# A change to a kernel

A Trainium2 kernel in raw Bass. Each change is traced through the code before it is run; then its result is given, and at the end why.

## The inputs

From the reference program:

~~~python
kernel_name = 'mk_decoder_preln_d4_seqx_r8_bf7e20'
~~~

The reference program's inputs, by name, type and shape:

~~~text
x: float32 [32, 56, 128]
ctx_768: float32 [32, 1500, 96]
mask_BxS_bf1: bool [32, 56]
mask_BxS2_bf1: bool [32, 1500]
L0_attn_sin: float32 [512, 8]
L0_attn_cos: float32 [512, 8]
L0_attn_decay: float32 [16, 2, 1]
L0_attn_Wq: float32 [128, 128]
L0_attn_Wv: float32 [128, 128]
L0_attn_Wo: float32 [128, 128]
L0_attn_Wg: float32 [128, 128]
L0_attn_ln_g: float32 [128]
L0_attn_ln_b: float32 [128]
L0_xattn_Wq: float32 [128, 128]
L0_xattn_Wk: float32 [96, 128]
L0_xattn_Wv: float32 [96, 128]
L0_xattn_W_film_in: float32 [128, 256]
L0_xattn_b_film_in: float32 [256]
L0_xattn_W_film_out: float32 [128, 256]
L0_xattn_b_film_out: float32 [256]
L0_xattn_g_norm_in: float32 [128]
L0_xattn_b_norm_in: float32 [128]
L0_xattn_g_norm_out: float32 [128]
L0_xattn_b_norm_out: float32 [128]
L0_xattn_g_ffn: float32 [128]
L0_xattn_b_ffn: float32 [128]
L0_xattn_W1: float32 [128, 512]
L0_xattn_b1: float32 [512]
L0_xattn_W2: float32 [512, 128]
L0_xattn_b2: float32 [128]
L0_xattn_log_dt: float32 [128]
L0_xattn_A_re: float32 [128, 64]
L0_xattn_A_im: float32 [128, 64]
L0_xattn_C_re: float32 [128, 64]
L0_xattn_C_im: float32 [128, 64]
L0_xattn_D_skip: float32 [128]
L0_xattn_mod_gate: float32 []
L0_ffn_Wfc_s: float32 [128, 512]
L0_ffn_bfc_s: float32 [512]
L0_ffn_Wproj_s: float32 [512, 128]
L0_ffn_bproj_s: float32 [128]
L0_ffn_Wr: float32 [128, 8]
L0_ffn_Wfc: float32 [8, 128, 512]
L0_ffn_bfc: float32 [8, 512]
L0_ffn_Wproj: float32 [8, 512, 128]
L0_ffn_bproj: float32 [8, 128]
L1_attn_g_ln: float32 [128]
L1_attn_Wq: float32 [128, 128]
L1_attn_Wkv: float32 [128, 256]
L1_attn_Wo: float32 [128, 128]
L1_xattn_Wq: float32 [128, 128]
L1_xattn_Wk: float32 [128, 96]
L1_xattn_Wv: float32 [128, 96]
L1_xattn_Wo: float32 [128, 128]
L1_xattn_bo: float32 [128]
L1_ffn_Wr: float32 [128, 8]
L1_ffn_br: float32 [8]
L1_ffn_W1: float32 [8, 128, 512]
L1_ffn_b1: float32 [8, 512]
L1_ffn_W2: float32 [8, 512, 128]
L1_ffn_b2: float32 [8, 128]
L2_attn_Wq: float32 [128, 128]
L2_attn_Wk: float32 [128, 128]
L2_attn_Wv: float32 [128, 128]
L2_attn_Wf1: float32 [128, 16]
L2_attn_Wf2: float32 [16, 128]
L2_attn_Wbeta: float32 [128, 8]
L2_attn_Wog1: float32 [128, 16]
L2_attn_Wog2: float32 [16, 128]
L2_attn_norm_w: float32 [128]
L2_attn_Wo: float32 [128, 128]
L2_xattn_Wq: float32 [128, 128]
L2_xattn_bq: float32 [128]
L2_xattn_Wkv: float32 [256, 96]
L2_xattn_bkv: float32 [256]
L2_xattn_Wo: float32 [128, 128]
L2_xattn_bo: float32 [128]
L2_ffn_in_proj_w: float32 [4, 384, 128]
L2_ffn_in_proj_b: float32 [4, 384]
L2_ffn_out_proj_w: float32 [4, 128, 128]
L2_ffn_out_proj_b: float32 [4, 128]
L2_ffn_ln1_w: float32 [4, 128]
L2_ffn_ln1_b: float32 [4, 128]
L2_ffn_lin1_w: float32 [4, 512, 128]
L2_ffn_lin1_b: float32 [4, 512]
L2_ffn_lin2_w: float32 [4, 128, 512]
L2_ffn_lin2_b: float32 [4, 128]
L2_ffn_ln2_w: float32 [4, 128]
L2_ffn_ln2_b: float32 [4, 128]
L2_ffn_gate_w: float32 [4, 128]
L2_ffn_gate_b: float32 [4]
L3_attn_wq: float32 [128, 128]
L3_attn_wk: float32 [128, 128]
L3_attn_wv: float32 [128, 128]
L3_attn_wproj: float32 [128, 128]
L3_attn_g_rms: float32 [8]
L3_xattn_Wq: float32 [128, 128]
L3_xattn_bq: float32 [128]
L3_xattn_Wk: float32 [96, 128]
L3_xattn_bk: float32 [128]
L3_xattn_Wv: float32 [96, 128]
L3_xattn_bv: float32 [128]
L3_ffn_CB: float32 [128, 128]
L3_ffn_SCB: float32 [128]
L3_ffn_bias: float32 [128]
~~~

## The kernel

This version passes the check below. Parts that the changes do not touch are left out, as marked.

~~~python
from contextlib import ExitStack, contextmanager
import concourse.bass as bass
from concourse import mybir
ALU = mybir.AluOpType
ACT = mybir.ActivationFunctionType
AX = mybir.AxisListType
F32 = mybir.dt.float32
U8 = mybir.dt.uint8
I32 = mybir.dt.int32
D = 128
NB = 32
S = 56
# ... lines 13 to 18 left out
HPT = 2
GRP = HEADS // HPT
R = HPT * S
NK = 1500
DC = 96
KT = 12
KW = NK // KT
DA = DC + 1
FF = 512
FC = FF // D
NEG = -1.0e30
TAKEN = -3.0e38
# ... lines 31 to 37 left out
class Core:
    def __init__(self, nc, st, dram):
        self.nc, self.dram = nc, dram
# ... lines 41 to 50 left out
        self.ps = st.enter_context(nc.psum_tensor("ps", [D, 8, 512], F32))
# ... lines 52 to 55 left out
    def sb(self, st, name, shape, dt=F32):
        self.uid += 1
        return st.enter_context(self.nc.sbuf_tensor(f"{name}_{self.uid}", shape, dt))
# ... lines 59 to 68 left out
class Chain:
    def __init__(self, eng, sem):
        self.eng, self.sem, self.n = eng, sem, 0
    def __call__(self, ins):
        self.n += 1
        ins.then_inc(self.sem, 1)
        self.eng.wait_ge(self.sem, self.n)
    def restart(self):
        self.eng.sem_clear(self.sem)
        self.n = 0
# ... lines 79 to 97 left out
def layer_norm(k, src, dst, gain=None, shift=None, square=None):
# ... lines 99 to 143 left out
def project(pe, k, first_bank, weight, src, ready, start=True, stop=True):
# ... lines 145 to 148 left out
def load_into(k, st, sp, loaded, pairs):
    for dst, src in pairs:
        sp.dma_start(dst, src).then_inc(loaded, 16)
def add_projection(k, weight, src, bias=None):
# ... lines 153 to 167 left out
def retention(k):
    nc = k.nc
    q, state, gate, v, lamb = k.w[0], k.w[1], k.w[2], k.w[3], k.w[4]
    with ExitStack() as st:
# ... lines 172 to 174 left out
        with signals(nc, *names) as (loaded, q_ready, v_ready, g_ready, q_moved, v_moved, g_moved, own_s), \
# ... lines 176 to 189 left out
            def _(act):
                for c in range(NCH):
                    act.wait_ge(q_ready, c + 1)
                    act.copy(q[:, ch(c)], k.bank(c)).then_inc(q_moved, 1)
                for c in range(NCH):
                    act.wait_ge(v_ready, c + 1)
                    act.copy(v[:, ch(c)], k.bank(4 + c)).then_inc(v_moved, 1)
# ... lines 197 to 219 left out
def over_pairs(eng, body, n=NB):
    body(0, 0, 0)
    body(0, 1, 1)
    with eng.Fori(1, n // 2 - 1) as i:
        body(i, 0, i * 2)
        body(i, 1, i * 2 + 1)
    body(n // 2 - 1, 0, n - 2)
    body(n // 2 - 1, 1, n - 1)
def since(b, back):
    return not isinstance(b, int) or b >= back
def more(b):
    return not isinstance(b, int) or b + 1 < NB
def over_quads(eng, body, n=NB):
# ... lines 233 to 241 left out
def self_attention(k, qf, kf, vsrc, wv, of, causal=None, bias=None, plus_one=False):
    nc = k.nc
    SP = 64
    NG2 = GRP // 2
    HO = HD + 1
    with ExitStack() as st:
# ... lines 248 to 250 left out
        mx = k.sb(st, "row_max", [R, 2, GRP])
# ... lines 252 to 257 left out
        with signals(nc, *names) as (zeroed, q_spread, v_staged, scores_ready, shifted, exp_done,
# ... lines 259 to 262 left out
            def _(pool):
# ... lines 264 to 272 left out
                def spread(b, par):
                    if since(b, 2):
                        pool.wait_ge(scores_ready, b - 1)
# ... lines 276 to 279 left out
                def body(i, m, b):
                    if before(b, 2):
                        spread(b + 2, m % 2)
                    if since(b, 2):
                        pool.wait_ge(v_ready, b - 1)
                    v3 = vsrc[:, cols(b)].rearrange("p (a t) -> p a t", a=1)
                    pool.tensor_copy(vin[:, m % 2, :, 0:S], bcast(v3, 1, 2)).then_inc(v_staged, 1)
# ... lines 287 to 290 left out
            def _(pe):
                def scores(b, par):
# ... lines 293 to 299 left out
                    mm.then_inc(scores_ready, 1)
                def sums(b, par):
                    pe.wait_ge(pt_moved, b + 1)
                    pe.wait_ge(v_moved, b + 1)
                    if since(b, 2):
                        pe.wait_ge(o_moved, b - 1)
                    out = k.ps[SP * par:SP * par + S, o_bank, 0:HEADS * HO].rearrange(
                        "p (g a h d) -> p g h a d", g=NG2, a=2, h=HPT)
                    for g in range(NG2):
                        for h in range(HPT):
                            mm = pe.matmul(out[:, g, h], pt[:, par, g, h * S:(h + 1) * S],
                                           vs[:, par, g, h].rearrange("p a d -> p (a d)"), start=True, stop=True)
                    mm.then_inc(o_ready, 1)
# ... lines 313 to 317 left out
                def body(i, m, b):
# ... lines 319 to 321 left out
                    pe.wait_ge(exp_done, b + 1)
# ... lines 323 to 347 left out
            def _(dve):
                own = Chain(dve, own_s)
                def shift(b, par, place):
                    dve.wait_ge(scores_ready, b + 1)
                    if since(b, 4):
                        dve.wait_ge(pt_ready, b - 3)
                    src = k.bank(par, p1=R).rearrange("p (g t) -> p g t", g=GRP)
                    dst = p[:, place, :, 0:S]
                    if causal is not None:
                        own(dve.tensor_tensor(dst, src, bcast(causal, 1, GRP), ALU.add))
                        src = dst
# ... lines 359 to 364 left out
                    else:
                        dve.tensor_tensor(dst, src, m3, ALU.subtract).then_inc(shifted, 1)
                def normalize(b, par, jpar):
                    dve.wait_ge(o_ready, b + 1)
                    rows = slice(SP * par, SP * par + S)
# ... lines 370 to 374 left out
                def body(i, m, b):
# ... lines 376 to 382 left out
                    for a in range(2):
                        rows = slice(SP * a, SP * a + SP)
                        dst = vs[rows, par, :, :, a, 0:HD]
                        src = k.ps[rows, 4 + par, 0:D].rearrange("p (g a h d) -> p g a h d", g=NG2, a=2, h=HPT)[:, :, a]
# ... lines 387 to 405 left out
            def _(act):
                def exps(b, place):
                    act.wait_ge(shifted, b + 1)
                    act.activation(p[:, place, :, 0:S], p[:, place, :, 0:S], ACT.Exp).then_inc(exp_done, 1)
# ... lines 410 to 413 left out
                def body(i, m, b):
                    par = m % 2
                    if before(b, 1):
                        exps(b + 1, (m + 1) % 4)
                    act.wait_ge(pt_ready, b + 1)
                    if since(b, 2):
                        act.wait_ge(o_ready, b - 1)
                    act.copy(pt[:, par].rearrange("p g t -> p (g t)"), k.bank(2 + par)).then_inc(pt_moved, 1)
                    if m == 2 and since(i, 1):
                        move_turned(i * 2 - 1)
                    if m == 0 and since(i, 1):
                        move_turned(i * 2 - 2)
# ... lines 426 to 448 left out
def qk_projection(k, wq, wk, src, q, kk, scale, bq=None, bk=None):
# ... lines 450 to 470 left out
def project_q(k, wq, q, scale, bias=None):
# ... lines 472 to 488 left out
        self.r = k.sb(st, "ctx_r", [KW, 2, KT, DA])
def cross_attention(k, nheads, qf, wka, wva, of):
# ... lines 491 to 493 left out
    RT = 128 if W % 128 == 0 else min(W, 2 * S)
# ... lines 495 to 497 left out
    HALVES = max(1, W // CH + (W % CH > 0))
# ... lines 499 to 502 left out
    with ExitStack() as st:
        cx = Context(k, st)
# ... lines 505 to 511 left out
        nm = k.sb(st, "neg_max", [RT, 2])
# ... lines 513 to 518 left out
        with signals(nc, *names) as (zeroed, heads_split, ctx_t_in0, ctx_t_in1, ctx_r_in0, ctx_r_in1, wk_ready,
# ... lines 520 to 522 left out
            ctx_t_in, ctx_r_in = (ctx_t_in0, ctx_t_in1), (ctx_r_in0, ctx_r_in1)
# ... lines 524 to 542 left out
                def body(i, m, b):
                    if head is not None:
                        head()
                    for t in range(NT):
                        step(i, m, b, t)
# ... lines 548 to 554 left out
            def _(sp):
                def body(i, m, b):
                    par = m % 2
                    if since(b, 2):
                        sp.wait_ge(score_ready, (b - 1) * (3 * NT))
                    sp.dma_start(cx.t[0:DC, par, :], k.dram["ctx_t"][bass.ds(b * DA, DC), :]).then_inc(ctx_t_in[par], 16)
                    if since(b, 2):
                        sp.wait_ge(sum_ready, (b - 1) * NT)
                    for r0, rows in ((0, 112), (112, KW - 112)):
                        sp.dma_start(cx.r[r0:r0 + rows, par].rearrange("p t d -> p (t d)"),
                                     k.dram["ctx_r"][bass.ds(b * KW + r0, rows), :]).then_inc(ctx_r_in[par], 16)
                over_sequences(sp, body)
            @block.gpsimd
            def _(pool):
                pool.memset(wvm[:, :, :], 0.0).then_inc(zeroed, 1)
                pool.wait_ge(zeroed, 1)
                pool.memset(cx.t[DC:DA, :, :], 1.0).then_inc(zeroed, 1)
# ... lines 572 to 587 left out
            def _(pe):
                def odd_bank_free(turned, queries, outputs):
                    wait_at_least(pe, at_moved, turned)
                    wait_at_least(pe, wk_moved, queries)
# ... lines 592 to 598 left out
                def score(i, m, b, t):
                    par = m % 2
                    if t == 0:
                        pe.wait_ge(wk_moved, (b + 1) * HALVES)
                        pe.wait_ge(ctx_t_in[par], loads(i, m, 0) * 16)
                    if since(b, 1) or t >= 1:
                        pe.wait_ge(exp_done, b * NT + t)
                    for c in range(3):
                        pe.matmul(k.bank(c, 0, K3, p1=RT), qp[:, par, t * RT:(t + 1) * RT],
                                  cx.t[:, par, c * K3:(c + 1) * K3], start=True, stop=True).then_inc(score_ready, 1)
                def turn(b, t, pb):
                    pe.wait_ge(exp_done, b * NT + (t + 1))
                    for c in range(3):
                        if c < 2:
                            wait_at_least(pe, pt_by_act, (b * NT + t - 1) * 2 + (c + 1) if since(b, 1) or t >= 1 else 0)
# ... lines 614 to 620 left out
                def total(i, m, d, b, t, pb):
                    cpar = (m + d) % 2
                    if t == 0:
                        pe.wait_ge(ctx_r_in[cpar], loads(i, m, d) * 32)
# ... lines 625 to 646 left out
                def step(i, m, b, t):
# ... lines 648 to 652 left out
                    last = isinstance(b, int) and b >= NB - 1
                    queries = NB * HALVES if last else (b + 1) * HALVES + made
# ... lines 655 to 661 left out
                    if t in WK_AT and not last:
                        queries = (b + 1) * HALVES + made + 1
# ... lines 664 to 679 left out
            def _(act):
                def move_queries(b, hf, par):
                    act.wait_ge(wk_ready, b * HALVES + (hf + 1))
                    n = NH * S
                    act.copy(qp[:, par, hf * n:(hf + 1) * n], k.bank(ODD_BANK, 0, n, p1=DA)).then_inc(wk_moved, 1)
                def step(i, m, b, t):
                    dw, tw = lagged(t, 3)
                    if tw == NT - 1 and exists(b, dw):
                        act.wait_ge(out_ready, b + (dw + 1))
                        act.copy(of[:, cols(b + dw)], k.bank(ODD_BANK, 0, S)).then_inc(out_moved, 1)
# ... lines 690 to 692 left out
                    if exists(b, dt):
# ... lines 694 to 696 left out
                        for c in range(2):
                            act.wait_ge(pt_ready, n * 3 + (c + 1))
                            act.copy(pt[:, pb, c * TB:(c + 1) * TB, :], turned(c)).then_inc(pt_by_act, 1)
                    if exists(b):
# ... lines 701 to 704 left out
                        act.activation(p[0:RT, pb, :].rearrange("p (c n) -> p c n", c=3), k.ps[0:RT, 0:3, 0:K3],
                                       ACT.Exp, bias=nm[:, pb:pb + 1]).then_inc(exp_done, 1)
                    da, ta = lagged(t, 2)
                    if exists(b, da):
# ... lines 709 to 711 left out
                        act.copy(pvs[:, ta * RT:(ta + 1) * RT], k.bank(ODD_BANK, 0, RT, p1=DA)).then_inc(at_moved, 1)
# ... lines 713 to 717 left out
            def _(dve):
                own = Chain(dve, own_s)
                def step(i, m, b, t):
# ... lines 721 to 729 left out
                    if exists(b):
# ... lines 731 to 735 left out
                        wait_at_least(dve, exp_done, n - 1)
                        dve.tensor_reduce(nm[:, pb:pb + 1], mxp[:, pb, :], AX.X, ALU.max, negate=True).then_inc(max_done, 1)
# ... lines 738 to 783 left out
def gates_to_dram(k, st, wr, br, lower8, gates_dram):
    nc = k.nc
    E = 8
    J = T // D
# ... lines 788 to 792 left out
    mx = k.sb(st, "top", [D, J])
    gt = k.sb(st, "gates_t", [E, T])
    with signals(nc, "logits_ready", "shifted", "exp_done", "gates_ready", "turned", "moved", "stored", "own_s") as (
# ... lines 796 to 806 left out
        def _(dve):
# ... lines 808 to 815 left out
            dve.wait_ge(exp_done, 1)
# ... lines 817 to 822 left out
        def _(act):
            act.wait_ge(shifted, 1)
            act.activation(l[:, :, :], l[:, :, :], ACT.Exp).then_inc(exp_done, 1)
            act.wait_ge(turned, 1)
            act.copy(gt[:, :], k.psf[0:E, 512:512 + T]).then_inc(moved, 1)
# ... lines 828 to 832 left out
def mixture(k, name, experts, func, gates_name):
# ... lines 834 to 837 left out
    with ExitStack() as st:
# ... lines 839 to 862 left out
        with signals(nc, *names) as (weights_in0, weights_in1, gate_in0, gate_in1, up_ready, hidden_ready, down_ready, down_read, own_s), \
# ... lines 864 to 876 left out
            def _(sp):
                def body(e, par):
                    if since(e, 2):
                        sp.wait_ge(down_ready, (e - 1) * NCH)
                        sp.wait_ge(down_read, (e - 1) * NCH)
                    sp.dma_start(wp[:, par, :], k.dram[name + "_e"][bass.ds(e * D, D), :]).then_inc(weights_in[par], 16)
                    if shared:
                        if not known_zero(e):
                            sp.dma_start(gb[:, par, :], bcast(gates_dram[bass.ds(e - 1, 1), :], 0, D)).then_inc(gate_in[par], 16)
                    else:
                        sp.dma_start(gb[:, par, :], bcast(gates_dram[bass.ds(e, 1), :], 0, D)).then_inc(gate_in[par], 16)
# ... lines 888 to 897 left out
                def body(e, par):
                    if known_zero(e):
                        up(e, par, 0)
                    for c in range(NCH):
                        if c + 1 < NCH:
                            up(e, par, c + 1)
                        elif not isinstance(e, int) or e + 1 < experts:
                            up(e + 1, 1 - par, 0)
                        pe.wait_ge(hidden_ready, (e * NCH + (c + 1)) * FC)
                        if since(e, 1) or c >= 2:
                            pe.wait_ge(down_read, e * NCH + (c - 1))
                        for f in range(FC):
                            mm = pe.matmul(k.bank(4 + c % 2), w2(par, f), hid[:, c % 2, f, :], start=(f == 0),
                                           stop=(f == FC - 1))
                        mm.then_inc(down_ready, 1)
                over_experts(pe, body)
            @block.scalar
            def _(act):
                def body(e, par):
                    for c in range(NCH):
                        for f in range(FC):
                            act.wait_ge(up_ready, (e * NCH + c) * FC + (f + 1))
                            if f == 0 and (since(e, 1) or c >= 2):
                                act.wait_ge(down_ready, e * NCH + (c - 1))
                            act.activation(hid[:, c % 2, f, :], k.bank(f), func, bias=b1(par, f)).then_inc(hidden_ready, 1)
                over_experts(act, body)
            @block.vector
            def _(dve):
                own = Chain(dve, own_s)
                def body(e, par):
                    own.restart()
                    for c in range(NCH):
                        dve.wait_ge(down_ready, e * NCH + (c + 1))
                        if shared and known_zero(e):
                            dve.scalar_tensor_tensor(out=k.x[:, ch(c)], in0=k.bank(4 + c % 2), scalar=b2(par),
                                                     in1=k.x[:, ch(c)], op0=ALU.add, op1=ALU.add).then_inc(down_read, 1)
                            continue
                        if c == 0:
                            dve.wait_ge(gate_in[par], gate_turn(e, par))
                        own(dve.scalar_tensor_tensor(out=tmp[:, c % 2, :], in0=k.bank(4 + c % 2), scalar=b2(par),
                                                     in1=gb[:, par, ch(c)], op0=ALU.add, op1=ALU.mult))
                        own(dve.tensor_tensor(k.x[:, ch(c)], k.x[:, ch(c)], tmp[:, c % 2, :], ALU.add))
                        dve.sem_inc(down_read, 1)
# ... lines 941 to 948 left out
def feed_forward(k, wp, src, dst, func, residual=None):
    nc = k.nc
    with ExitStack() as st:
        hid = k.sb(st, "hidden", [D, 2, FC, CH])
        with signals(nc, "up_ready", "hidden_ready", "down_ready", "down_read") as (
# ... lines 954 to 974 left out
            def _(act):
                for c in range(NCH):
                    if c >= 2:
                        act.wait_ge(down_ready, c - 1)
                    for f in range(FC):
                        act.wait_ge(up_ready, c * FC + f + 1)
                        act.activation(hid[:, c % 2, f, :], k.bank(f), func,
                                       bias=wp[:, 2 * FF + f:2 * FF + f + 1]).then_inc(hidden_ready, 1)
# ... lines 983 to 990 left out
def encoder_mixture(k):
# ... lines 992 to 996 left out
    with ExitStack() as st:
# ... lines 998 to 1006 left out
        mx = k.sb(st, "top", [NB, 1])
# ... lines 1008 to 1014 left out
        with signals(nc, *names) as (loaded, mean_done, logits_ready, shifted, exp_done, gates_ready, stored,
# ... lines 1016 to 1032 left out
            def _(act):
                act.wait_ge(shifted, 1)
                act.activation(l[:, :, :], l[:, :, :], ACT.Exp).then_inc(exp_done, 1)
            @block.vector
            def _(dve):
# ... lines 1038 to 1044 left out
                dve.tensor_scalar(l[:, 0, :], l[:, 0, :], mx[:, :], None, ALU.subtract).then_inc(shifted, 1)
                dve.wait_ge(exp_done, 1)
# ... lines 1047 to 1050 left out
        with nc.Fori(0, E) as e:
            with signals(nc, "weights_in") as (weights_in,), nc.Block() as block:
                @block.sync
                def _(sp):
                    rows = bass.ds(e * D, D)
                    sp.dma_start(wa[:, :], k.dram["L2f_w"][rows, :]).then_inc(weights_in, 16)
                    sp.dma_start(wf[:, :], k.dram["L2f_ff"][rows, :]).then_inc(weights_in, 16)
                    sp.dma_start(vec[:, :], k.dram["L2f_vec"][rows, :]).then_inc(weights_in, 16)
                    sp.dma_start(bv[:, :], bcast(k.dram["L2f_bv"][bass.ds(e, 1), :], 0, D)).then_inc(weights_in, 16)
# ... lines 1060 to 1084 left out
def rope_attention(k):
    nc = k.nc
    q, kk, o = k.w[0], k.w[1], k.w[2]
    with ExitStack() as st:
# ... lines 1089 to 1102 left out
        for t, scale in ((q, HD ** -0.5), (kk, 1.0)):
            names = ("squared", "ms_ready", "logged", "rms_ready", "normed", "rot_ready", "own_s")
            with signals(nc, *names) as (squared, ms_ready, logged, rms_ready, normed, rot_ready, own_s), \
# ... lines 1106 to 1115 left out
                def _(act):
                    for c in range(NCH):
                        act.activation(sq[:, ch(c)], t[:, ch(c)], ACT.Square).then_inc(squared, 1)
                    for c in range(NCH):
                        act.wait_ge(ms_ready, c + 1)
                        act.activation(sq[:, ch(c)], k.bank(c), ACT.Ln, bias=k.eps5[:, :]).then_inc(logged, 1)
                    for c in range(NCH):
                        act.wait_ge(logged, c + 1)
                        act.activation(sq[:, ch(c)], sq[:, ch(c)], ACT.Exp, scale=-0.5).then_inc(rms_ready, 1)
# ... lines 1125 to 1166 left out
def delta_rnn(k):
# ... lines 1168 to 1175 left out
    with ExitStack() as st:
# ... lines 1177 to 1193 left out
        with signals(nc, "loaded", "low_ready", "low_moved") as (loaded, low_ready, low_moved), nc.Block() as block:
# ... lines 1195 to 1204 left out
            def _(act):
                for c in range(NCH):
                    act.wait_ge(low_ready, c + 1)
                    act.copy(low[0:PW, ch(c)], k.bank(c, p1=PW)).then_inc(low_moved, 1)
                act.wait_ge(low_moved, NCH)
        with ExitStack() as st2:
            xs = k.sb(st2, "x_token", [D, 2, TB, NB])
            ls = k.sb(st2, "low_token", [PW, 2, TB, NB])
            with signals(nc, "staged", "raw_ready", "raw_moved") as (staged, raw_ready, raw_moved), \
                    nc.Block() as block:
                @block.gpsimd
                def _(pool):
                    def body(i, par, n):
                        if since(n, 2):
                            pool.wait_ge(raw_ready, n - 1)
                        at = bass.ds(n * TB, TB)
                        pool.tensor_copy(xs[:, par], k.xn[:, :].rearrange("p (b t) -> p t b", t=S)[:, at, :]).then_inc(staged, 1)
                        pool.tensor_copy(ls[:, par], low[0:PW, :].rearrange("p (b t) -> p t b", t=S)[:, at, :]).then_inc(staged, 1)
                    over_pairs(pool, body, S // TB)
                @block.tensor
                def _(pe):
                    def body(i, par, n):
                        pe.wait_ge(staged, n * 2 + 2)
                        if since(n, 2):
                            pe.wait_ge(raw_moved, n - 1)
                        for t in range(TB):
                            for g in range(G):
                                out = k.ps[NB * g:NB * (g + 1), par, t * RAW:(t + 1) * RAW]
                                pe.matmul(out[:, 0:QKV + GH], xs[:, par, t, :], wg[:, g, :], start=True, stop=True)
                        for t in range(TB):
                            for g in range(G):
                                out = k.ps[NB * g:NB * (g + 1), par, t * RAW:(t + 1) * RAW]
                                mm = pe.matmul(out[:, QKV + GH:RAW], ls[:, par, t, :], low2[:, g, :], start=True,
                                               stop=True)
                        mm.then_inc(raw_ready, 1)
                    over_pairs(pe, body, S // TB)
                @block.scalar
                def _(act):
                    def body(i, par, n):
                        act.wait_ge(raw_ready, n + 1)
                        act.copy(raw[:, bass.ds(n * TB, TB), :],
                                 k.bank(par, 0, TB * RAW).rearrange("p (t c) -> p t c", t=TB)).then_inc(raw_moved, 1)
                    over_pairs(act, body, S // TB)
        with signals(nc, "silus", "sigmoids", "squared", "logged", "rstd_ready", "own_s") as (
                silus, sigmoids, squared, logged, rstd_ready, own_s), nc.Block() as block:
            @block.scalar
            def _(act):
# ... lines 1252 to 1254 left out
                act.activation(rn[:, :, :], rn[:, :, :], ACT.Ln, bias=k.eps6[:, :]).then_inc(logged, 1)
                act.wait_ge(logged, 1)
                act.activation(rn[:, :, :], rn[:, :, :], ACT.Exp, scale=-0.5).then_inc(rstd_ready, 1)
            @block.vector
            def _(dve):
                own = Chain(dve, own_s)
                dve.wait_ge(silus, 1)
                own(dve.tensor_tensor(sq[:, :, :], kk, kk, ALU.mult))
                dve.tensor_reduce(rn[:, :, :], by_head(sq[:, :, :]), AX.X, ALU.add).then_inc(squared, 1)
# ... lines 1264 to 1270 left out
        with ExitStack() as st2:
# ... lines 1272 to 1274 left out
            with signals(nc, "own_s") as (own_s,), nc.Block() as block:
                @block.vector
                def _(dve):
                    own = Chain(dve, own_s)
                    own(dve.memset(state[:, :, :, :], 0.0))
                    with dve.Fori(0, S) as t:
                        own.restart()
                        at = bass.ds(t, 1)
# ... lines 1283 to 1289 left out
                        own(dve.tensor_reduce(us, tw, AX.X, ALU.add))
# ... lines 1291 to 1294 left out
                        own(dve.tensor_reduce(us, tw, AX.X, ALU.add))
# ... lines 1296 to 1300 left out
                        own(dve.tensor_reduce(small(o), tw, AX.X, ALU.add))
        with signals(nc, "squared", "logged", "rstd_ready", "y_ready", "turned", "moved", "out_ready", "own_s") as (
                squared, logged, rstd_ready, y_ready, turned, moved, out_ready, own_s), nc.Block() as block:
# ... lines 1304 to 1308 left out
            def _(dve):
                own = Chain(dve, own_s)
                own(dve.tensor_tensor(o[:, :, :], o[:, :, :], gate, ALU.mult))
                own(dve.tensor_tensor(sq[:, :, :], o[:, :, :], o[:, :, :], ALU.mult))
                dve.tensor_reduce(rn[:, :, :], by_head(sq[:, :, :]), AX.X, ALU.add).then_inc(squared, 1)
# ... lines 1314 to 1322 left out
            def _(act):
                act.wait_ge(squared, 1)
                act.activation(rn[:, :, :], rn[:, :, :], ACT.Ln, bias=k.eps6[:, :], scale=1.0 / HW).then_inc(logged, 1)
                act.wait_ge(logged, 1)
                act.activation(rn[:, :, :], rn[:, :, :], ACT.Exp, scale=-0.5).then_inc(rstd_ready, 1)
                for n in range(S // TG):
                    act.wait_ge(turned, n + 1)
                    act.copy(yt[:, n * TG:(n + 1) * TG, :],
                             k.bank(n % 2, 0, TG * D, p1=PW).rearrange("p (t c) -> p t c", t=TG)).then_inc(moved, 1)
            @block.tensor
            def _(pe):
                pe.wait_ge(y_ready, 1)
                for n in range(S // TG):
                    if n >= 2:
                        pe.wait_ge(moved, n - 1)
                    for t in range(TG):
                        mm = pe.transpose(k.bank(n % 2, t * D, (t + 1) * D, p1=PW), o[:, n * TG + t, :], k.ident[:, :])
                    mm.then_inc(turned, 1)
                pe.wait_ge(moved, S // TG)
                for c in range(NCH):
                    for g in range(G):
                        mm = pe.matmul(k.bank(4 + c), wo[:, g, :],
                                       yt[:, c * TC:(c + 1) * TC, g * NB:(g + 1) * NB], start=(g == 0), stop=(g == G - 1))
                    mm.then_inc(out_ready, 1)
def top_k_attention(k, qf, wka, bias_dram, cm):
    nc = k.nc
# ... lines 1349 to 1379 stand in the diff
                def body(i, par, b):
                    if since(b, 2):
                        sp.wait_ge(scores_ready, (b - 1) * 2)
                    sp.dma_start(cx.t[0:DC, par, :], k.dram["ctx_t"][bass.ds(b * DA, DC), :]).then_inc(ctx_t_in[par], 16)
                    sp.dma_start(cx.t[DC:DA, par, :], bias_dram[bass.ds(b, 1), :]).then_inc(ctx_t_in[par], 16)
                    if since(b, 2):
                        sp.wait_ge(cm_ready, b - 1)
                    for r0, rows in ((0, 112), (112, KW - 112)):
                        sp.dma_start(cx.r[r0:r0 + rows, par].rearrange("p t d -> p (t d)"),
                                     k.dram["ctx_r"][bass.ds(b * KW + r0, rows), :]).then_inc(ctx_r_in[par], 16)
                over_pairs(sp, body)
            @block.gpsimd
            def _(pool):
                pool.tensor_tensor(wkm[:, :, :], bcast(wka.rearrange("p (a d) -> p a d", a=1), 1, H),
                                   bcast(k.heads4[:, :].rearrange("p (h a) -> p h a", a=1), 2, DA),
# ... lines 1395 to 1403 stand in the diff
                    mm.then_inc(qp_ready, 1)
                    pe.wait_ge(ctx_t_in[par], i * 32 + 32)
                    pe.wait_ge(qp_moved, b + 1)
                    for t in range(2):
                        if since(b, 1):
                            pe.wait_ge(scores_moved, b * 2 + (t - 1))
                        for c in range(3):
# ... lines 1411 to 1428 stand in the diff
                    for n in range(KT):
# ... lines 1430 to 1511 stand in the diff
    own(dve.tensor_tensor(out[0], out[0], tmp, ALU.subtract))
    own(dve.tensor_tensor(out[1], a[0], b[1], ALU.mult))
    own(dve.tensor_tensor(tmp, a[1], b[0], ALU.mult))
    own(dve.tensor_tensor(out[1], out[1], tmp, ALU.add))
MAGIC = 12582912.0
def round_off(own, dve, x, inv, parts, n, r):
    own(dve.tensor_scalar(n, x, inv, MAGIC, ALU.mult, ALU.add))
    own(dve.tensor_scalar(n, n, -MAGIC, None, ALU.add))
    own(dve.scalar_tensor_tensor(out=r, in0=n, scalar=-parts[0], in1=x, op0=ALU.mult, op1=ALU.add))
    for part in parts[1:]:
        own(dve.scalar_tensor_tensor(out=r, in0=n, scalar=-part, in1=r, op0=ALU.mult, op1=ALU.add))
def precise_exp(own, dve, x, out, n, r, bits):
    own(dve.tensor_scalar(x, x, -87.0, 88.0, ALU.max, ALU.min))
    round_off(own, dve, x, 1.4426950408889634, (0.693359375, -2.12194440e-4), n, r)
    own(dve.tensor_scalar(out, r, 1.0 / 8, 1.0, ALU.mult, ALU.add))
    for d in range(7, 0, -1):
        own(dve.tensor_tensor(out, out, r, ALU.mult))
        own(dve.tensor_scalar(out, out, 1.0 / d, 1.0, ALU.mult, ALU.add))
# ... lines 1530 to 1532 left out
def conv_kernel(k, vec, s4, kern):
    nc = k.nc
    N = 64
    TWO_PI = 6.283185307179586
    PARTS = (6.28125, 0.0019353071795864769)
    with ExitStack() as st:
        z = [k.sb(st, f"powers{i}", [D, S, N]) for i in range(2)]
        big = k.sb(st, "tmp_powers", [D, 24, N])
        sm = {n: k.sb(st, "s4_" + n, [D, N]) for n in
              ("ar", "ai", "n", "r", "er", "ei", "mag", "t", "cr", "ci", "gr", "gi", "hr", "hi", "sn", "cs")}
        bits = k.sb(st, "s4_bits", [D, N], I32)
        with signals(nc, "angles_ready", "sines_ready", "own_s") as (angles_ready, sines_ready, own_s), \
                nc.Block() as block:
            S4 = {n: t[:, :] for n, t in sm.items()}
# ... lines 1547 to 1553 left out
            def _(dve):
                own = Chain(dve, own_s)
# ... lines 1556 to 1561 left out
                round_off(own, dve, S4["ai"], 1.0 / TWO_PI, PARTS, S4["n"], S4["r"])
# ... lines 1563 to 1568 left out
                dve.sem_inc(angles_ready, 1)
# ... lines 1570 to 1577 left out
                own(dve.reciprocal(S4["cr"], S4["cr"]))
# ... lines 1579 to 1594 left out
                own(dve.tensor_reduce(kern, z[0][:, :, :], AX.X, ALU.add))
                own(dve.tensor_scalar(kern, kern, 2.0, None, ALU.mult))
def film(k, w, bias, gate, ct, t, tmp):
    nc = k.nc
    with signals(nc, "scale_ready", "shift_ready", "own_s") as (scale_ready, shift_ready, own_s), nc.Block() as block:
# ... lines 1600 to 1604 left out
        def _(dve):
            own = Chain(dve, own_s)
            for c in range(NCH):
                dve.wait_ge(scale_ready, c + 1)
                own(dve.tensor_scalar(tmp[:, ch(c)], k.bank(c), bias[:, 0:1], gate, ALU.add, ALU.mult))
# ... lines 1610 to 1612 left out
                own(dve.tensor_scalar(tmp[:, ch(c)], k.bank(4 + c), bias[:, 1:2], gate, ALU.add, ALU.mult))
                own(dve.tensor_tensor(t[:, ch(c)], t[:, ch(c)], tmp[:, ch(c)], ALU.add))
def film_conv_layer(k):
# ... lines 1616 to 1618 left out
    bias_dram = nc.dram_tensor("mask_bias", (NB, NK), F32).ap()
    with ExitStack() as st:
# ... lines 1621 to 1629 left out
        with ExitStack() as st2:
            m8 = k.sb(st2, "mask8", [NB, NK], U8)
            mb = k.sb(st2, "mask_b", [NB, NK])
            with signals(nc, "loaded", "bias_ready", "stored") as (loaded, bias_ready, stored), nc.Block() as block:
# ... lines 1634 to 1652 left out
        with signals(nc, "ct_ready", "own_s") as (ct_ready, own_s), nc.Block() as block:
# ... lines 1654 to 1657 left out
            def _(dve):
                own = Chain(dve, own_s)
# ... lines 1660 to 1710 left out
def layouts(np, a):
# ... lines 1712 to 1723 left out
    rows = lambda v, n: np.broadcast_to(f(v), (n,) + f(v).shape)
# ... lines 1725 to 1783 left out
    d["join"] = np.tile(np.eye(S, dtype=np.float32) * np.float32(0.25), (HPT, 1))
# ... lines 1785 to 1818 left out
    dram = {n: nc.dram_tensor(f"in_{n}", v.shape, mybir.dt.from_np(v.dtype), kind="ExternalInput").ap()
            for n, v in arrays.items()}
# ... lines 1821 to 1824 left out
~~~

## The check

Each version is built for the chip and then run in the instruction-level simulator with its race detector on. The run must end, and the outputs must be finite and agree with the reference within bounds. A version can fail by a data race, a semaphore race, a deadlock, NaN or inf, wrong values, a read of memory that it has not written, or a refusal by the build. The simulator fills memory that was never written with NaN and refuses most reads of bytes that still belong to an earlier tile.

## Change 1, to the kernel above

~~~diff
--- before.py
+++ after.py
@@ -1349,31 +1349,48 @@
     H = 4
     W = H * S
     K3 = NK // 3
-    ROUNDS = 4
+    TOP = 32
+    ROUNDS = TOP // 8
+    PARTS = 20
+    PK = NK // PARTS
+    CAND = 8 * PARTS
+    COUNT = float((TOP - 1) - (NK - TOP))
     KB = CH // S
     with ExitStack() as st:
         cx = Context(k, st)
         wkm = k.sb(st, "wk_heads", [D, H, DA])
         qp = k.sb(st, "q_ctx", [DA, 2, W])
-        sc = k.sb(st, "scores", [R, 2, NK])
-        left = k.sb(st, "left", [R, 2, NK])
+        sc = k.sb(st, "scores", [R, 2, 2, NK])
+        left = k.sb(st, "left", [R, NK])
         ex = k.sb(st, "exps", [R, 2, 2, NK])
-        top = k.sb(st, "top", [R, 2, 8 * ROUNDS])
-        etop = k.sb(st, "exp_top", [R, 2, 8 * ROUNDS])
-        nm = k.sb(st, "neg_max", [R, 2, 1])
-        sm = k.sb(st, "row_sum", [R, 2, 1])
+        signs = k.sb(st, "signs", [R, NK])
+        cand = k.sb(st, "candidates", [R, CAND])
+        top = k.sb(st, "top", [R, 2, 2, TOP])
+        etop = k.sb(st, "exp_top", [R, TOP])
+        thr = k.sb(st, "threshold", [R, 2, 2, 1])
+        nthr = k.sb(st, "neg_threshold", [R, 2, 2, 1])
+        nm = k.sb(st, "neg_max", [R, 2, 2, 1])
+        cnt = k.sb(st, "count", [R, 2, 2, 1])
+        bad = k.sb(st, "row_bad", [R, 2, 2, 1])
+        bad_row = k.sb(st, "rows_bad", [1, 2, 2, R])
+        bad_max = k.sb(st, "any_bad", [1, 2, 2, 1])
+        bad_int = k.sb(st, "any_bad_int", [1, 2, 2, 1], I32)
+        sm = k.sb(st, "row_sum", [R, 2, 2, 1])
         join = k.sb(st, "join", [R, S])
         joinn = k.sb(st, "join_norm", [R, 2, 2, S])
         am = k.sb(st, "probs_mean", [KW, KT, S])
         names = ("join_in", "ones_set", "heads_split", "ctx_t_in0", "ctx_t_in1", "ctx_r_in0", "ctx_r_in1",
-                 "qp_ready", "qp_moved", "scores_ready", "scores_moved", "max_found", "first_taken", "top_found",
-                 "exp_done", "sum_done", "probs_ready", "join_ready", "am_ready", "am_moved", "cm_ready",
-                 "cm_moved", "own_s")
+                 "qp_ready", "qp_moved", "scores_ready", "scores_moved", "top_found", "counted", "bad_ready",
+                 "bad_in0", "bad_in1", "exp_done", "decided", "sum_done", "probs_ready", "join_ready", "am_ready",
+                 "am_moved", "cm_ready", "cm_moved", "own_s", "exact_s", "pool_turns")
         with signals(nc, *names) as (join_in, ones_set, heads_split, ctx_t_in0, ctx_t_in1, ctx_r_in0, ctx_r_in1,
-                                     qp_ready, qp_moved, scores_ready, scores_moved, max_found, first_taken,
-                                     top_found, exp_done, sum_done, probs_ready, join_ready, am_ready, am_moved,
-                                     cm_ready, cm_moved, own_s), nc.Block() as block:
-            ctx_t_in, ctx_r_in = (ctx_t_in0, ctx_t_in1), (ctx_r_in0, ctx_r_in1)
+                                     qp_ready, qp_moved, scores_ready, scores_moved, top_found, counted,
+                                     bad_ready, bad_in0, bad_in1, exp_done, decided, sum_done, probs_ready,
+                                     join_ready, am_ready, am_moved, cm_ready, cm_moved, own_s, exact_s,
+                                     pool_turns), nc.Block() as block:
+            ctx_t_in, ctx_r_in, bad_in = (ctx_t_in0, ctx_t_in1), (ctx_r_in0, ctx_r_in1), (bad_in0, bad_in1)
+            def ahead(b, d):
+                return not isinstance(b, int) or b + d < NB
             @block.sync
             def _(sp):
                 sp.dma_start(join[:, :], k.dram["join"]).then_inc(join_in, 16)
@@ -1395,9 +1412,22 @@
                                    ALU.mult).then_inc(heads_split, 1)
                 pool.wait_ge(heads_split, 1)
                 pool.memset(qp[DC:DA, :, :], 1.0).then_inc(ones_set, 1)
+                def body(i, par, b):
+                    for t in range(2):
+                        pool.wait_ge(decided, b * 2 + (t + 1))
+                        pool.wait_ge(exp_done, b * 2 + (t + 1))
+                        pool.sem_inc(pool_turns, 1)
+                        pool.scalar_tensor_tensor(out=ex[:, par, t, :], in0=sc[:, par, t, :], scalar=thr[:, par, t, :],
+                                                  in1=ex[:, par, t, :], op0=ALU.is_ge,
+                                                  op1=ALU.mult).then_inc(probs_ready, 1)
+                over_pairs(pool, body)
             @block.tensor
             def _(pe):
                 def prepare(i, b, par):
+                    if since(b, 3):
+                        pe.wait_ge(am_moved, b - 2)
+                    elif not since(b, 2) and b == 1:
+                        pe.wait_ge(qp_moved, 1)
                     for h in range(H):
                         mm = pe.matmul(k.bank(6, h * S, (h + 1) * S, p1=DA), wkm[:, h, :], qf[:, cols(b)], start=True,
                                        stop=True)
@@ -1411,18 +1441,17 @@
                             mm = pe.matmul(k.bank(3 * t + c, 0, K3, p1=R), qp[:, par, t * R:(t + 1) * R],
                                            cx.t[:, par, c * K3:(c + 1) * K3], start=True, stop=True)
                         mm.then_inc(scores_ready, 1)
-                def body(i, par, b):
-                    if more(b):
-                        prepare(i if par == 0 else i + 1, b + 1, 1 - par)
+                def means(i, b, par, queries):
                     pe.wait_ge(probs_ready, b * 2 + 2)
                     pe.wait_ge(join_ready, b * 2 + 2)
-                    pe.wait_ge(qp_moved, (b + 2) if more(b) else NB)
+                    pe.wait_ge(qp_moved, queries)
                     if since(b, 1):
                         pe.wait_ge(cm_moved, b)
                     for n in range(KT):
                         for t in range(2):
                             mm = pe.matmul(k.bank(6 + n // KB, (n % KB) * S, (n % KB + 1) * S, p1=KW),
-                                           ex[:, par, t, n * KW:(n + 1) * KW], joinn[:, par, t, :], start=(t == 0), stop=(t == 1))
+                                           ex[:, par, t, n * KW:(n + 1) * KW], joinn[:, par, t, :], start=(t == 0),
+                                           stop=(t == 1))
                     mm.then_inc(am_ready, 1)
                     pe.wait_ge(ctx_r_in[par], i * 32 + 32)
                     pe.wait_ge(am_moved, b + 1)
@@ -1430,82 +1459,152 @@
                         mm = pe.matmul(k.bank(7, 0, S, p1=DC), cx.r[:, par, n, 0:DC], am[:, n, :], start=(n == 0),
                                        stop=(n == KT - 1))
                     mm.then_inc(cm_ready, 1)
+                def body(i, par, b):
+                    if ahead(b, 2):
+                        prepare(i + 1, b + 2, par)
+                    if since(b, 1):
+                        means(i if par == 1 else i - 1, b - 1, 1 - par, (b + 3) if ahead(b, 2) else NB)
                 pe.wait_ge(heads_split, 1)
                 pe.wait_ge(ones_set, 1)
                 prepare(0, 0, 0)
+                prepare(0, 1, 1)
                 over_pairs(pe, body)
+                means(NB // 2 - 1, NB - 1, 1, NB)
             @block.scalar
             def _(act):
+                act.preload_act_table_set("natural_log_exp_and_others")
                 def move_qp(b, par):
                     act.wait_ge(qp_ready, b + 1)
                     act.copy(qp[0:DC, par, :], k.bank(6, 0, W, p1=DC)).then_inc(qp_moved, 1)
-                def move_scores(b, t):
+                def move_scores(b, t, par):
                     act.wait_ge(scores_ready, b * 2 + (t + 1))
-                    if since(b, 1):
-                        act.wait_ge(first_taken, b * 2 + (t - 1))
-                        act.wait_ge(exp_done, b * 2 + (t - 1))
-                    act.copy(sc[:, t, :].rearrange("p (a n) -> p a n", a=3),
+                    if since(b, 2):
+                        act.wait_ge(probs_ready, b * 2 + (t - 3))
+                    act.copy(sc[:, par, t, :].rearrange("p (a n) -> p a n", a=3),
                              k.ps[0:R, 3 * t:3 * t + 3, 0:K3]).then_inc(scores_moved, 1)
-                def move_means(b):
+                def move_am(b):
                     act.wait_ge(am_ready, b + 1)
                     act.copy(am[:, 0:KB, :].rearrange("p a t -> p (a t)"), k.bank(6, p1=KW))
                     act.copy(am[:, KB:KT, :].rearrange("p a t -> p (a t)"),
                              k.bank(7, 0, (KT - KB) * S, p1=KW)).then_inc(am_moved, 1)
+                def move_cm(b):
                     act.wait_ge(cm_ready, b + 1)
                     act.copy(cm[:, cols(b)], k.bank(7, 0, S, p1=DC)).then_inc(cm_moved, 1)
+                def send_bad(b, t, par):
+                    act.wait_ge(bad_ready, b * 2 + (t + 1))
+                    act.dma_start(bad_row[0:1, par, t, :], bad[:, par, t, :]).then_inc(bad_in[t], 16)
+                def count(b, t, par):
+                    act.wait_ge(top_found, b * 2 + (t + 1))
+                    act.activation(signs[:, :], sc[:, par, t, :], ACT.Sign, bias=nthr[:, par, t, :],
+                                   accum_out=cnt[:, par, t, :]).then_inc(counted, 1)
+                def exps(b, t, par):
+                    if since(b, 2):
+                        act.wait_ge(am_ready, b - 1)
+                    act.activation(ex[:, par, t, :], sc[:, par, t, :], ACT.Exp, bias=nm[:, par, t, :]).then_inc(exp_done, 1)
+                def sums(b, t, par):
+                    act.wait_ge(decided, b * 2 + (t + 1))
+                    act.activation(etop[:, :], top[:, par, t, :], ACT.Exp, bias=nm[:, par, t, :],
+                                   accum_out=sm[:, par, t, :]).then_inc(sum_done, 1)
                 def body(i, par, b):
-                    for t in range(2):
-                        if t == 1:
-                            if since(b, 1):
-                                move_means(b - 1)
-                            if more(b):
-                                move_qp(b + 1, 1 - par)
-                        act.wait_ge(max_found, b * 2 + (t + 1))
-                        if since(b, 2):
-                            act.wait_ge(am_ready, b - 1)
-                        act.activation(ex[:, par, t, :], sc[:, t, :], ACT.Exp, bias=nm[:, t, :]).then_inc(exp_done, 1)
-                        if t == 0:
-                            move_scores(b, 1)
-                        elif more(b):
-                            move_scores(b + 1, 0)
-                        act.wait_ge(top_found, b * 2 + (t + 1))
-                        act.activation(etop[:, t, :], top[:, t, :], ACT.Exp, bias=nm[:, t, :],
-                                       accum_out=sm[:, t, :]).then_inc(sum_done, 1)
+                    if since(b, 1):
+                        send_bad(b - 1, 1, 1 - par)
+                    count(b, 0, par)
+                    if since(b, 1):
+                        exps(b - 1, 1, 1 - par)
+                    if ahead(b, 1):
+                        move_scores(b + 1, 0, 1 - par)
+                    if since(b, 1):
+                        sums(b - 1, 1, 1 - par)
+                    if since(b, 2):
+                        move_am(b - 2)
+                    send_bad(b, 0, par)
+                    count(b, 1, par)
+                    if since(b, 2):
+                        move_cm(b - 2)
+                    if ahead(b, 2):
+                        move_qp(b + 2, par)
+                    exps(b, 0, par)
+                    if ahead(b, 1):
+                        move_scores(b + 1, 1, 1 - par)
+                    sums(b, 0, par)
                 move_qp(0, 0)
-                move_scores(0, 0)
+                move_scores(0, 0, 0)
+                move_scores(0, 1, 0)
+                move_qp(1, 1)
                 over_pairs(act, body)
-                move_means(NB - 1)
+                send_bad(NB - 1, 1, 1)
+                exps(NB - 1, 1, 1)
+                sums(NB - 1, 1, 1)
+                for b in (NB - 2, NB - 1):
+                    move_am(b)
+                    move_cm(b)
             @block.vector
             def _(dve):
                 own = Chain(dve, own_s)
+                exact_own = Chain(dve, exact_s)
                 dve.wait_ge(join_in, 16)
+                def rounds(own_, src, spare, best, last):
+                    for r in range(ROUNDS):
+                        own_(dve.max(best[:, 8 * r:8 * r + 8], src))
+                        if r < ROUNDS - 1 or last:
+                            own_(dve.match_replace(spare, best[:, 8 * r:8 * r + 8], src, TAKEN))
+                        src = spare
+                def start(b, t, par):
+                    dve.wait_ge(scores_moved, b * 2 + (t + 1))
+                    if since(b, 2):
+                        dve.wait_ge(probs_ready, b * 2 + (t - 3))
+                    own(dve.memset(sm[:, par, t, :], 0.0))
+                    own(dve.memset(cnt[:, par, t, :], 0.0))
+                    for c in range(PARTS):
+                        mx = dve.max(cand[:, 8 * c:8 * c + 8], sc[:, par, t, c * PK:(c + 1) * PK])
+                    own(mx)
+                def mark(b, t, par):
+                    dve.wait_ge(counted, b * 2 + (t + 1))
+                    dve.tensor_scalar(bad[:, par, t, :], cnt[:, par, t, :], COUNT, None,
+                                      ALU.not_equal).then_inc(bad_ready, 1)
+                def find(b, t, par):
+                    best = top[:, par, t, :]
+                    rounds(own, cand[:, :], cand[:, :], best, False)
+                    own(dve.tensor_scalar(nm[:, par, t, :], best[:, 0:1], -1.0, None, ALU.mult))
+                    own(dve.tensor_copy(thr[:, par, t, :], best[:, TOP - 1:TOP]))
+                    dve.tensor_scalar(nthr[:, par, t, :], best[:, TOP - 1:TOP], -1.0, None,
+                                      ALU.mult).then_inc(top_found, 1)
+                def decide(i, b, t, par):
+                    dve.wait_ge(bad_in[t], b * 16 + 16)
+                    own(dve.tensor_reduce(bad_max[:, par, t, :], bad_row[:, par, t, :], AX.X, ALU.max))
+                    own(dve.tensor_copy(bad_int[:, par, t, :], bad_max[:, par, t, :]))
+                    some = dve.value_load(bad_int[0:1, par, t, :], min_val=0, max_val=1)
+                    with dve.If(some > 0):
+                        exact_own.restart()
+                        dve.wait_ge(exp_done, b * 2 + (t + 1))
+                        exact_own(dve.memset(thr[:, par, t, :], 1.0))
+                        rounds(exact_own, sc[:, par, t, :], left[:, :], top[:, par, t, :], True)
+                        exact_own(dve.tensor_scalar(sc[:, par, t, :], left[:, :], TAKEN, -TAKEN, ALU.is_equal, ALU.mult))
+                    dve.sem_inc(decided, 1)
+                def finish(b, t, par):
+                    dve.wait_ge(sum_done, b * 2 + (t + 1))
+                    own(dve.reciprocal(sm[:, par, t, :], sm[:, par, t, :]))
+                    if since(b, 2):
+                        dve.wait_ge(am_ready, b - 1)
+                    dve.tensor_scalar(joinn[:, par, t, :], join[:, :], sm[:, par, t, :], None, ALU.mult).then_inc(join_ready, 1)
                 def body(i, par, b):
                     for t in range(2):
                         own.restart()
-                        dve.wait_ge(scores_moved, b * 2 + (t + 1))
+                        start(b, t, par)
+                        before_ = (b, 0, par) if t == 1 else (b - 1, 1, 1 - par)
+                        if t == 1 or since(b, 1):
+                            mark(*before_)
                         if since(b, 1):
-                            dve.wait_ge(sum_done, b * 2 + (t - 1))
-                        own(dve.memset(sm[:, t, :], 0.0))
-                        for r in range(ROUNDS):
-                            src = sc[:, t, :] if r == 0 else left[:, t, :]
-                            best = top[:, t, 8 * r:8 * r + 8]
-                            own(dve.max(best, src))
-                            if r == 0:
-                                dve.tensor_scalar(nm[:, t, :], top[:, t, 0:1], -1.0, None, ALU.mult).then_inc(max_found, 1)
-                            if r == ROUNDS - 1:
-                                dve.sem_inc(top_found, 1)
-                            own(dve.match_replace(left[:, t, :], best, src, TAKEN))
-                            if r == 0:
-                                dve.sem_inc(first_taken, 1)
-                        dve.wait_ge(exp_done, b * 2 + (t + 1))
-                        dve.scalar_tensor_tensor(out=ex[:, par, t, :], in0=left[:, t, :], scalar=TAKEN, in1=ex[:, par, t, :],
-                                                 op0=ALU.is_equal, op1=ALU.mult).then_inc(probs_ready, 1)
-                        dve.wait_ge(sum_done, b * 2 + (t + 1))
-                        own(dve.reciprocal(sm[:, t, :], sm[:, t, :]))
-                        if since(b, 2):
-                            dve.wait_ge(am_ready, b - 1)
-                        dve.tensor_scalar(joinn[:, par, t, :], join[:, :], sm[:, t, :], None, ALU.mult).then_inc(join_ready, 1)
+                            finish(b - 1, t, 1 - par)
+                        find(b, t, par)
+                        if t == 1 or since(b, 1):
+                            decide(i, *before_)
                 over_pairs(dve, body)
+                own.restart()
+                mark(NB - 1, 1, 1)
+                finish(NB - 1, 0, 1)
+                decide(0, NB - 1, 1, 1)
+                finish(NB - 1, 1, 1)
 def complex_times(own, dve, out, a, b, tmp):
     own(dve.tensor_tensor(out[0], a[0], b[0], ALU.mult))
     own(dve.tensor_tensor(tmp, a[1], b[1], ALU.mult))
~~~

### Trace

1. The hunks, in the diff's order.
   - Constants: TOP=32, ROUNDS=4, PARTS=20, PK=75, CAND=160, COUNT=31-1468=-1437.
   - Buffers: `sc` gains a parity axis, `left` loses its axis, and `signs`, `cand`, `thr`, `nthr`, `cnt`, `bad`, `bad_row`, `bad_max`, `bad_int` are new. `top`, `nm` and `sm` gain parity.
   - Semaphores: `max_found` and `first_taken` go. `counted`, `bad_ready`, `bad_in0/1`, `decided`, `exact_s` and `pool_turns` come.
   - Pool: a body that masks `ex` by `sc >= thr`.
   - PE `prepare`: a new wait on `am_moved` or `qp_moved` before the bank 6 matmuls. The body becomes `prepare(b + 2)` then `means(b - 1)`, banks 6 and 7.
   - ACT: the body is split into small steps, with a Sign count, a DMA of `bad` and an earlier `move_qp`.
   - DVE: candidates per part, a count check, and a conditional exact path.

2. Space. `sc` grows by 12000 bytes per partition, `left` shrinks by 6000, `signs` adds 6000, `cand` 640, and the rest is below about 1 KiB. The standing allocations of the core are left out, so no total can be formed.

3. New operands. The Pool `scalar_tensor_tensor` reads `sc`, `thr` and `ex`, all SBUF, so the Trainium skill's ban on GpSimd access to PSUM is not touched. `bad[:, par, t, :]` is [112, 1] and `bad_row[0:1, par, t, :]` is [1, 112]: both SBUF, 112 elements of 4 bytes each. `bad_int` is written by `tensor_copy` before `value_load`, and `own` waits between them. No refusal shows in these lines.

4. First writers of the new names. `cnt` and `sm` are memset in `start`. `cand` is filled by 20 maxima of 75 columns, which cover 1500. `find` writes `top`, `nm`, `thr` and `nthr` before the `top_found` increment. That increment sits on the last of these, and the earlier ones pass through `own`. `count` waits for `top_found`. `bad` follows `counted`, and `bad_row` follows `bad_ready` with `bad_in[t]` waited to `b * 16 + 16`. `exps` has no wait of its own on `nm`, but it follows `count` of the same block on ACT, which waited. Every first read here has an earlier writer.

5. Does the first DVE trip on block (0,1) meet a cycle? At b=0, t=1, DVE runs `start`, `mark(0,0)` after `counted` 1, `find(0,1)`, then `decide(0,0)`, which needs `bad_in[0]` at 16. ACT issues that DMA in `send_bad(0, 0, 0)`, after `bad_ready` 1, before it reaches `count(0, 1)`. `bad_ready` 1 comes from `mark(0,0)`, which precedes `find(0,1)`, so no cycle. In the exact branch, `exp_done >= 1` comes from ACT's `exps(0, 0)`, which waits for nothing in DVE's branch. ACT reaches it after `move_qp(2, 0)`, which needs PE's `prepare(2)`. Closed, provided `prepare(2)` runs.

6. PE, opening. `prepare(0, 0, 0)` runs: `since(0,3)` is false and b is not 1, so no wait. Later it waits `pe.wait_ge(qp_moved, b + 1)`, so `qp_moved >= 1`. ACT gives that in `move_qp(0, 0)`. `prepare(0, 1, 1)` waits `qp_moved` 1, writes bank 6, then waits `qp_moved >= 2`, given by ACT's `move_qp(1, 1)`. Its scores wait `scores_moved` at 1 and 2, given by `move_scores(0, 0, 0)` and `move_scores(0, 1, 0)`, which precede `move_qp(1, 1)`. Closed.

7. PE, body(0,0,0): `ahead(0, 2)` holds, so `prepare(1, 2, 0)`. `since(2,3)` is false, and `not since(b, 2)` is false, so no new wait. Is bank 6 free? `prepare(1)` already waited for `qp_moved >= 2`, so its last reader has finished. The matmuls raise `qp_ready` to 3, and `move_qp(2, 0)` in ACT's body(0) raises `qp_moved` to 3. Scores of block 2 need `scores_moved` at 3 and 4, from `move_scores(1, ...)` in ACT's body(0). Then `since(0, 1)` is false, so no `means`. Closed.

8. PE, body(0,1,1): `ahead(1, 2)` holds, so `prepare(1, 3, 1)`. Now `since(3, 3)` is true and the line is
   `pe.wait_ge(am_moved, b - 2)`, that is `am_moved >= 1`. Who raises it? Only `move_am`, on its second copy: `.then_inc(am_moved, 1)`. For the first increment, `move_am(0)` waits `act.wait_ge(am_ready, b + 1)`, so `am_ready >= 1`. `am_ready` comes from `mm.then_inc(am_ready, 1)` in `means`. The first `means` is `means(0, 0, 0, 4)`, in this same body, after `prepare(1, 3, 1)`. PE stands in front of it.

9. Might another call of `means` or another route satisfy the wait? `means` is called in `body` under `since(b, 1)`, and once after `over_pairs`. Body 0 calls none, and no `means` call precedes `over_pairs`, only waits and the two `prepare` calls. So `am_ready` is 0 when PE reaches the wait.

10. The ACT side as a cross-check. `move_am(b - 2)` runs under `since(b, 2)`, first in body(2). Before that, ACT's body(1) holds `move_qp(3, 1)`, which waits `qp_ready >= 4`. That increment belongs to `prepare(3)`, behind PE's wait. So even with `am_ready` set, ACT could not reach `move_am(0)`. The loop closes twice: PE on `am_moved` 1, ACT on `qp_ready` 4.

11. Do the earlier steps actually carry PE to this wait? ACT's body(1) needs `top_found` 3, from `find(1, 0)`. On DVE that comes after `mark(0,1)` (`counted` 2) and `finish(0,0)`, which waits `sum_done` 1 from `sums(0, 0, 0)` at the end of ACT's body(0). `sums` waits `decided` 1, from step 5. All of these advance. Only `am_moved` has no source.

12. A race met before that? `ex` is written by ACT and masked by Pool behind `exp_done` and `decided`. `sc` of parity 0 is overwritten in `move_scores(2, 0, 0)`, which waits `probs_ready >= 4 + 0 - 3 = 1`, behind Pool's read of (0,0). The DVE and ACT reads of that slice precede `decided` and `exp_done`, which Pool waited for. Bank 6 for blocks 0 to 2 closed in steps 6 and 7. `bad_in[t]` has one DMA in flight at a time, since `mark` for the next block of the same t follows `decide` of this one. `own.restart()` clears a count that every `own` call has already waited for. In this block `exact_s` is cleared only inside the branch, under the same rule. None of these opens.

13. Weighing. The wait in `prepare(3)` asks for a count that only a later instruction of the same PE stream can lead to, on every schedule. It is met in the second trip, with constants known. Legality of the new Pool, DVE-branch and DMA operands is the lesser risk, since a refusal would come first. The forecast is a hang.

Verdict before the run: it deadlocks (chance of passing: 3 in 100).

### Result

The version was refused by the build.

~~~text
ValueError: I-771: Engine Pool is invalid for TensorScalarPtr instruction. Must be DVE. A scalar_tensor_tensor runs only on the Vector engine (DVE), and the compiler refuses the program. Use nc.vector.scalar_tensor_tensor
  line 1408, in top_k_attention: @block.gpsimd
  line 1423, in _: over_pairs(pool, body)
  line 221, in over_pairs: body(0, 0, 0)
  line 1420, in body: pool.scalar_tensor_tensor(out=ex[:, par, t, :], in0=sc[:, par, t, :], scalar=thr[:, par, t, :],
~~~

## Trying a fix

The message refuses Pool as the engine of `scalar_tensor_tensor`, which lowers to TensorScalarPtr; line 1420, the body added under `@block.gpsimd`, set it off. Step 3 checked only memory. A repair must mask `ex` by legal instructions; two Pool `tensor_tensor` calls keep the work there, with a wait between. Two hangs stand behind it. Steps 7 to 10 show `prepare(1, 3, 1)` waiting for `am_moved` 1 before `means(0)`; bank 6 was last used by means of block b - 4, so b - 3 suffices. That prepare also needs `ctx_t` of block 3, which SP issues after waiting `cm_ready` 1 for block 2's `ctx_r`, again from `means(0)`. SP must issue each `ctx_t` before the preceding block's `ctx_r`; reordering PE instead would block ACT's `move_qp`.

~~~diff
--- before.py
+++ after.py
@@ -1395,9 +1395,13 @@
             def _(sp):
                 sp.dma_start(join[:, :], k.dram["join"]).then_inc(join_in, 16)
-                def body(i, par, b):
+                def load_t(b, par):
                     if since(b, 2):
                         sp.wait_ge(scores_ready, (b - 1) * 2)
                     sp.dma_start(cx.t[0:DC, par, :], k.dram["ctx_t"][bass.ds(b * DA, DC), :]).then_inc(ctx_t_in[par], 16)
                     sp.dma_start(cx.t[DC:DA, par, :], bias_dram[bass.ds(b, 1), :]).then_inc(ctx_t_in[par], 16)
+                load_t(0, 0)
+                def body(i, par, b):
+                    if more(b):
+                        load_t(b + 1, 1 - par)
                     if since(b, 2):
                         sp.wait_ge(cm_ready, b - 1)
@@ -1417,14 +1421,15 @@
                         pool.wait_ge(decided, b * 2 + (t + 1))
                         pool.wait_ge(exp_done, b * 2 + (t + 1))
-                        pool.sem_inc(pool_turns, 1)
-                        pool.scalar_tensor_tensor(out=ex[:, par, t, :], in0=sc[:, par, t, :], scalar=thr[:, par, t, :],
-                                                  in1=ex[:, par, t, :], op0=ALU.is_ge,
-                                                  op1=ALU.mult).then_inc(probs_ready, 1)
+                        pool.tensor_tensor(sc[:, par, t, :], sc[:, par, t, :], bcast(thr[:, par, t, :], 1, NK),
+                                           ALU.is_ge).then_inc(pool_turns, 1)
+                        pool.wait_ge(pool_turns, b * 2 + (t + 1))
+                        pool.tensor_tensor(ex[:, par, t, :], ex[:, par, t, :], sc[:, par, t, :],
+                                           ALU.mult).then_inc(probs_ready, 1)
                 over_pairs(pool, body)
             @block.tensor
             def _(pe):
                 def prepare(i, b, par):
-                    if since(b, 3):
-                        pe.wait_ge(am_moved, b - 2)
+                    if since(b, 4):
+                        pe.wait_ge(am_moved, b - 3)
                     elif not since(b, 2) and b == 1:
                         pe.wait_ge(qp_moved, 1)
~~~

Pool now uses `tensor_tensor`, as the kernel already does there. The comparison may overwrite `sc`: `decided` and `exp_done` cover its readers, and `move_scores` waits for `probs_ready`. `pool_turns` reaches 64 in step with its wait. `prepare(3)` has no unreachable count, and its `ctx_t` precedes the `cm_ready` wait. Risks are refusal of `is_ge` on Pool, the untested branch or the reshaping DMA of `bad`, and SBUF space. No further wait cycle shows. Chance of passing: 62 in 100.

The patched version was refused by the build.

~~~text
AssertionError: tensor_tensor on nc.gpsimd: is_ge with in0 dt.float32, in1 dt.float32 and out dt.float32 has no Pool-engine datapath: with a floating-point out the Pool engine runs only pow, or add, subtract and mult on floating-point inputs (neuron-cc: NCC_IBIR766 "the Pool engine only supports pow/add/subtract/mult for float TensorTensor", or NCC_IXCG966 / NCC_IXCG083 when in0 is a 32- or 64-bit integer); use nc.vector.tensor_tensor
  line 1412, in top_k_attention: @block.gpsimd
  line 1428, in _: over_pairs(pool, body)
  line 221, in over_pairs: body(0, 0, 0)
  line 1423, in body: pool.tensor_tensor(sc[:, par, t, :], sc[:, par, t, :], bcast(thr[:, par, t, :], 1, NK),
~~~

### A second try, on top of the first

The first patch fell short: its cause was right about `scalar_tensor_tensor`, but its replacement, `tensor_tensor` with `ALU.is_ge` at line 1423, is refused too. The message allows Pool with a floating-point out only pow, add, subtract and mult, so a comparison giving float32 must run on DVE. The multiply into `ex` is legal on Pool and can stay, which keeps the masking of `ex` off DVE. `decide` is the place for the comparison: it knows whether the exact branch rewrote `sc` and `thr`, and `tensor_scalar` takes `thr` as a per-partition scalar. It overwrites `sc`, which ACT reads in `exps`, so it must wait for `exp_done` at `b * 2 + (t + 1)` outside the branch too. `decided` must then show the comparison complete, since Pool reads its result, so here it rides on the comparison itself.

~~~diff
--- before.py
+++ after.py
@@ -1421,7 +1421,4 @@
                         pool.wait_ge(decided, b * 2 + (t + 1))
                         pool.wait_ge(exp_done, b * 2 + (t + 1))
-                        pool.tensor_tensor(sc[:, par, t, :], sc[:, par, t, :], bcast(thr[:, par, t, :], 1, NK),
-                                           ALU.is_ge).then_inc(pool_turns, 1)
-                        pool.wait_ge(pool_turns, b * 2 + (t + 1))
                         pool.tensor_tensor(ex[:, par, t, :], ex[:, par, t, :], sc[:, par, t, :],
                                            ALU.mult).then_inc(probs_ready, 1)
@@ -1586,5 +1583,7 @@
                         rounds(exact_own, sc[:, par, t, :], left[:, :], top[:, par, t, :], True)
                         exact_own(dve.tensor_scalar(sc[:, par, t, :], left[:, :], TAKEN, -TAKEN, ALU.is_equal, ALU.mult))
-                    dve.sem_inc(decided, 1)
+                    dve.wait_ge(exp_done, b * 2 + (t + 1))
+                    dve.tensor_scalar(sc[:, par, t, :], sc[:, par, t, :], thr[:, par, t, :], None,
+                                      ALU.is_ge).then_inc(decided, 1)
                 def finish(b, t, par):
                     dve.wait_ge(sum_done, b * 2 + (t + 1))
~~~

Pool's `body` runs only float32 mult. The new `exp_done` wait closes no cycle: ACT issues `exps(b, 0)` before `sums(b, 0)`, and `exps(b, 1)` needs only `count(b + 1, 0)`, whose `top_found` comes before that `decide`. `move_scores` still waits for `probs_ready` before refilling `sc`. Both hangs stay mended. What remains is untested: the [112, 1] to [1, 112] DMA of `bad`, `dve.If` with `exact_s` and same-engine ordering of buffers now shared. Chance of passing: 64 in 100.

The patched version passed the check.

The run confirms the split: DVE compares, Pool multiplies; the patched version was not run on a chip. The patch cures the fault. It gives up the comparison on Pool and makes DVE wait for `exp_done` on every block. No run tested the `prepare` or SP hunk alone.

"Step 3 checked only memory" is false: it also compared shapes. "must run on DVE" goes too far: the message covers only Pool's `tensor_tensor`. "needs only `count(b + 1, 0)`" omits `am_ready`, met by `means(b - 2)`.

## Why change 1 failed

An operation must exist on the engine that issues it, wherever its operands lie; the two messages are the source of the rule. Before the change, `dve` issued the masking `scalar_tensor_tensor`, which kept these lines legal. For the hangs, found in the code and never run: a wait may not ask for a count that only later work of its own stream leads to, directly or through SP. The earlier order, `prepare` of the next block and then the means of this one, asked for none.

On a chip. The build refuses this version, so no program exists and nothing reaches a chip.

The trace in hindsight. Step 3 went wrong. It checked the memories of the Pool `scalar_tensor_tensor`, and memories and shapes only for the DMA of `bad`, and closed with "No refusal shows in these lines", without asking whether Pool has the operation at all. Every other printed `scalar_tensor_tensor` is issued through `dve`, while the printed Pool code of the kernel before the change has `memset`, `tensor_copy` and `tensor_tensor`; that contrast called for the check. Step 13 then ranked legality as the lesser risk, although it noted that a refusal comes first.

The hang of steps 8 to 10 is sound by the code, but was not run. The patched version lacks it: `prepare` waits for `am_moved` only from block 4, for `b - 3`. At block 4 that is 1, after `means(0)`.

The trace visited no SP line and so missed a second cycle, also not run: the load of `cx.t` for block 3 stood behind `cm_ready` 1. In the patched version `load_t(b + 1, 1 - par)` comes before that wait. So step 11's "Only `am_moved` has no source" is too narrow: `cm_ready` 1 has none either.

Step 2 undercounts. `bad_row` alone is [1, 2, 2, 112] in float32, 1792 bytes in its partition, so the rest is not below about 1 KiB. This did not decide the result.

To carry over. When a change moves an instruction to another engine, check first that this engine has the operation, before its operands or semaphores: here a `scalar_tensor_tensor` is accepted on the Vector engine only, and Pool's float `tensor_tensor` takes no comparison.
